# A change to a kernel

A Trainium2 kernel in raw Bass. Each change is traced through the code before it is run; then its result is given, and at the end why.

## The reference

~~~python
import numpy as np
import jax
import jax.numpy as jnp
def _softmax(x, axis=-1):
    return jax.nn.softmax(x, axis=axis)
def _gelu(x):
    return jax.nn.gelu(x, approximate=True)
def _silu(x):
    return jax.nn.silu(x)
def _sigmoid(x):
    return jax.nn.sigmoid(x)
def _layernorm(x, axis=-1, eps=1e-05):
    m = jnp.mean(x, axis=axis, keepdims=True)
    v = jnp.var(x, axis=axis, keepdims=True)
    return (x - m) / jnp.sqrt(v + eps)
def _scatter_add(tgt, idx, src, axis=0):
    return tgt.at[idx].add(src)
def _segment_sum(src, seg, n):
    return jax.ops.segment_sum(src, seg, n)
kernel_name = 'mk_rec_standalone_d1_rec_r8_7e6605'
def setup_inputs(seed: int=0):
    np.random.seed(seed)
    _w = jnp.asarray
    def _rec_inputs():
        import jax
        import jax.numpy as jnp
        _rk = jax.random.key(seed)
        r_emb_inputs = 7.22013e-05 + 1.00017 * jax.random.normal(jax.random.fold_in(_rk, 1), (2048, 16, 256), jnp.float32)
        return r_emb_inputs
    r_emb_inputs = _rec_inputs()
    def _L0_rec_setup():
        import jax, jax.numpy as jnp
        import numpy as np
        NUM_FIELDS = 16
        EMBED = 256
        BATCH = 256
        NUM_PAIRS = NUM_FIELDS * (NUM_FIELDS - 1) // 2
        key = jax.random.key(seed)
        k1, k2, k3 = jax.random.split(key, 3)
        emb_inputs = jax.random.normal(k1, (BATCH, NUM_FIELDS, EMBED), dtype=jnp.float32)
        bound = 1.0 / np.sqrt(NUM_PAIRS)
        weight = jax.random.uniform(k2, (NUM_PAIRS, EMBED, EMBED), dtype=jnp.float32, minval=-bound, maxval=bound)
        bias = jax.random.uniform(k3, (NUM_PAIRS, EMBED), dtype=jnp.float32, minval=-bound, maxval=bound)
        return {'emb_inputs': emb_inputs, 'weight': weight, 'bias': bias}
    _L0_rec_all = _L0_rec_setup()
    _L0_rec_in = {k: v for k, v in _L0_rec_all.items() if k in ('weight', 'bias')}
    del _L0_rec_all
    return {'r_emb_inputs': r_emb_inputs, 'L0_rec_weight': _L0_rec_in['weight'], 'L0_rec_bias': _L0_rec_in['bias']}
def reference(r_emb_inputs, L0_rec_weight, L0_rec_bias):
    import jax
    import jax.numpy as jnp
    def _L0_rec_ref(emb_inputs, weight, bias):
        import jax, jax.numpy as jnp
        import numpy as np
        NUM_FIELDS = 16
        EMBED = 256
        BATCH = 256
        NUM_PAIRS = NUM_FIELDS * (NUM_FIELDS - 1) // 2
        row_idx, col_idx = np.triu_indices(NUM_FIELDS, k=1)
        p = emb_inputs[:, row_idx]
        q = emb_inputs[:, col_idx]
        out = jnp.einsum('bpe,pef->bpf', p, weight) * q + bias
        return out
    y = _L0_rec_ref(r_emb_inputs, L0_rec_weight, L0_rec_bias)
    return y
_drawn_inputs = setup_inputs
def setup_inputs(seed=0):
    import zlib
    import numpy as np
    out = dict(_drawn_inputs(seed))
    spreads = {}
    factors = {}
    for name, (base, spread) in spreads.items():
        noise = np.random.default_rng([zlib.crc32(name.encode()), seed]).standard_normal(out[name].shape)
        drawn = base * np.exp(spread * noise) if base else spread * noise
        out[name] = jnp.asarray(drawn.astype(out[name].dtype))
    for name, factor in factors.items():
        out[name] = (out[name] * factor).astype(out[name].dtype)
    return out
~~~

## The kernel

This version passes the check below.

~~~python
from contextlib import ExitStack
import concourse.bass as bass
from concourse import mybir
F32 = mybir.dt.float32
F32R = mybir.dt.float32r
ALU = mybir.AluOpType
ACTF = mybir.ActivationFunctionType
P = 128
FIELDS = 16
EMBED = 256
BATCH = 2048
PAIRS = FIELDS * (FIELDS - 1) // 2
BLOCKS = 2
COLS = BATCH // BLOCKS
CHUNKS = EMBED // P
BANK = 512
TILES = COLS // BANK
PLACES = FIELDS - 2
STAGES = 14
RAWS = 6
WARMERS = 20
HI, LO = 0, 1
PRODUCTS = ((HI, HI), (HI, LO), (LO, HI))
ROWS = FIELDS - 1
A12, A21, A11, A22 = 0, 1, 2, 3
PLAIN_BLOCK = ((1, 0), (0, 1))
W_A12, W_S3, W_S4, W_A22, W_A11, W_S1, W_S2 = range(7)
T1, T2, T3, T4 = 0, 1, 2, 3
CHAIN, C12_BANK, C11_BANK, C22_BANK = (0, 2), (1, 3), 4, 5
SUMS = -1
SHARE = {15: 10, 14: 9, 13: 8, 12: 8, 11: 7, 10: 6, 9: 6, 8: 5, 7: 4, 6: 3, 5: 2}
FIRST_FACTORS = [FIELDS - 3, FIELDS - 2] + list(range(FIELDS - 4, -1, -1))
START = FIRST_FACTORS[0]
def row_field(row):
    return FIRST_FACTORS[row % ROWS]
class Unit:
    def __init__(self, n, blk, i, j):
        self.n, self.blk, self.i, self.j = n, blk, i, j
        self.pair = i * (2 * FIELDS - 1 - i) // 2 + j - i - 1
        self.turn = None
        self.raw = None
        self.plain_before = None
class Half:
    def __init__(self, unit, m, banks, h):
        self.unit, self.m, self.banks = unit, m, banks
        self.count = CHUNKS * unit.n + m
        self.h = h
        self.before = None
        self.next = None
        self.strassens = 0
class Turn:
    def __init__(self, n, row, k, length):
        self.n, self.row, self.k, self.length = n, row, k, length
        self.a = self.b = None
        self.halves = []
        self.h = None
        self.h_c11 = None
        self.next = self.prior = None
        self.opens = False
    @property
    def left(self):
        return self.length - 1 - self.k
def second_factors(row):
    i = row_field(row)
    if i == START:
        return list(range(i + 1, FIELDS))
    if i == 1:
        return list(range(FIELDS - 2, 1, -1)) + [FIELDS - 1]
    if i == 0:
        return [13, 15, 12, 11, 10, 9, 8, 7, 1, 14, 6, 5, 4, 3, 2]
    return list(range(FIELDS - 1, i, -1))
def halves_by_turn(row):
    pairs = FIELDS - 1 - row_field(row)
    share = SHARE.get(pairs, 0)
    if not share:
        return [(False, CHUNKS)] * pairs
    trail = [(False, CHUNKS)] if row == BLOCKS * ROWS - 1 else []
    while CHUNKS * (pairs - share - len(trail)) < share:
        share -= 1
    halves = CHUNKS * (pairs - share)
    halves -= CHUNKS * len(trail)
    lead = []
    while halves > 2 * share:
        lead.append((False, CHUNKS))
        halves -= CHUNKS
    counts = [1] * share
    for k in [share - 1, 0] + list(range(share - 2, 0, -1)):
        counts[k] += sum(counts) < halves
    return lead + [(True, c) for c in counts] + trail
def all_turns():
    turns, half = [], 0
    pending, last_in, unit, previous = None, {}, None, None
    plains, strassens, weights = [], [], []
    for row in range(BLOCKS * ROWS):
        blk, i = row // ROWS, row_field(row)
        seconds = second_factors(row)
        plan = halves_by_turn(row)
        first = True
        for k, (with_a, count) in enumerate(plan):
            turn = Turn(len(turns), row, k, len(plan))
            turn.b = pending
            if with_a:
                turn.a = pending = Unit(len(strassens), blk, i, seconds.pop(0))
                pending.turn = turn.n + 1
                pending.plain_before = last_in.get(pending.n % 2)
                strassens.append(pending)
                weights.append(pending)
                turn.opens, first = first, False
            else:
                pending = None
            if turn.b:
                turn.h, turn.h_c11 = half, half + 3
                half += 4
            elif turn.a:
                turn.h_c11 = half
                half += 2
            for _ in range(count):
                m = 0 if unit is None else 1
                if m == 0:
                    unit = Unit(len(plains), blk, i, seconds.pop(0))
                    plains.append(unit)
                    weights.append(unit)
                banks = SUMS if with_a or m == 1 else len(strassens) % 2
                this = Half(unit, m, banks, half)
                this.before, this.strassens = last_in.get(banks), len(strassens)
                last_in[banks] = this
                if previous:
                    previous.next = this
                previous = this
                half += 2
                turn.halves.append(this)
                unit.turn = turn.n
                if m == 1:
                    unit = None
            if turns:
                turn.prior, turns[-1].next = turns[-1], turn
            turns.append(turn)
    for number, u in enumerate(weights):
        u.raw = number
    return turns, plains, strassens, weights
TURNS, PLAIN, STRASSEN, WEIGHTS = all_turns()
UNIT_OF = {(u.blk, u.i, u.j): u for u in WEIGHTS}
LAST_TURN = {t.row: t for t in TURNS if t.left == 0}
FIRST_TURN = {t.row: t for t in TURNS if t.k == 0}
LAST_STRASSEN = {t.row: t.a for t in TURNS if t.a}
TROWS = sorted(LAST_STRASSEN)
def place(blk, f, again=0):
    if f == 1:
        f = 13 if again else 15
    elif f == 0:
        f = 14
    if blk == 1:
        f = {13: 12, 12: 13, 14: 11, 11: 14}.get(f, f)
    return f - 2
def first_key(row):
    return (row // ROWS, row_field(row), 0)
def second_key(u):
    again = u.j == 1 or (u.j == 15 and u.i <= 1) or (u.j == 14 and u.i == 0)
    return (u.blk, u.j, int(again))
def all_loads():
    loads = {t.n: [] for t in TURNS}
    def behind(blk, i, j, key):
        u = UNIT_OF[blk, i, j]
        loads[u.turn + 1].append((key, u))
    for blk in range(BLOCKS):
        rows = range(ROWS * blk, ROWS * (blk + 1))
        for row in rows[1:-2]:
            i = row_field(row + 2)
            if 2 <= i < (12 if blk == 0 else 11):
                loads[FIRST_TURN[row].n].append(((blk, i, 0), None if blk == 0 else UNIT_OF[0, 0, i]))
        behind(blk, 2, 15, (blk, 1, 0))
        loads[FIRST_TURN[rows[-2]].n].append(((blk, 15, 1), None))
        behind(blk, 1, 14, (blk, 0, 0))
        loads[FIRST_TURN[rows[-1]].n].append(((blk, 14, 1), None))
        behind(blk, 0, 13, (blk, 1, 1))
    behind(0, 0, 15, (1, 15, 0))
    behind(0, 0, 12, (1, 13, 0))
    behind(0, 0, 11, (1, 14, 0))
    behind(0, 0, 1, (1, 12, 0))
    behind(0, 0, 14, (1, 11, 0))
    return loads
FIRST_LOADS = [(0, 14, 0), (0, 15, 0), (0, 12, 0)]
LOADS = all_loads()
def all_landings():
    counts, landings = [0] * PLACES, {}
    for key in FIRST_LOADS + [key for t in TURNS for key, _ in LOADS[t.n]]:
        counts[place(*key)] += 1 if key in FIRST_LOADS else CHUNKS * TILES
        landings[key] = counts[place(*key)]
    return landings
def loads_in(turn):
    quarters = []
    for key, u in LOADS[turn.prior.n] if turn.prior else []:
        if not urgent(key):
            quarters.append((key, None, 1))
    for key, u in LOADS[turn.n]:
        quarters.append((key, u, 0))
        if urgent(key):
            quarters.append((key, None, 1))
    return quarters
def urgent(key):
    return key in ((0, 1, 0), (0, 0, 0), (1, 13, 0), (1, 1, 0), (1, 0, 0))
LANDINGS = all_landings()
def rounds_next(turn):
    if turn.row + 1 == BLOCKS * ROWS:
        return False
    if turn.row not in LAST_STRASSEN:
        return turn.left == (2 if turn.length == 4 else 0)
    late = {0: 4, 1: 4, START: 2}.get(row_field(turn.row + 1), 5)
    return turn.left == {3: 2, 4: 3, 5: 4}.get(turn.length, late)
def lowers_next(turn, t):
    if turn.row not in LAST_STRASSEN:
        return rounds_next(turn)
    behind = turn.prior if t == 0 or lowers_both(turn) else turn.prior.prior
    return behind.row == turn.row and rounds_next(behind)
def lowers_both(turn):
    return turn.row not in LAST_STRASSEN or turn.length <= 5 or row_field(turn.row + 1) in (0, 1, START)
def prepares(turn):
    return [half.next for half in turn.halves if half.next and half.next.count >= 2]
def has_t(row):
    return row in LAST_STRASSEN
def sums_t1_t3(turn):
    return has_t(turn.row + 1) and turn.left == {3: 1, 4: 1}.get(turn.length, 2)
def sums_t2_t4(turn):
    return has_t(turn.row + 1) and turn.left == {3: 0}.get(turn.length, 1)
def next_has_t(turn):
    return turn.left == 0 and has_t(turn.row + 1)
def all_stores():
    counts, holder, freed_by = [0] * STAGES, [None] * STAGES, {}
    for t in TURNS:
        tiles = [(t.h, 2), (t.h + 2, 1)] if t.b else []
        tiles += [(t.h_c11, 1)] if t.a else []
        for h, length in tiles + [(half.h, 2) for half in t.halves]:
            freed_by[h] = sorted({holder[(h + k) % STAGES] for k in range(length)} - {None})
            counts[h % STAGES] += 1
            for k in range(length):
                holder[(h + k) % STAGES] = (h % STAGES, counts[h % STAGES])
    return counts, freed_by
STORES, FREED_BY = all_stores()
def interaction_kernel(nc, xt, wt, bt, out):
    with ExitStack() as ctx:
        def sbuf(name, shape, dtype):
            return ctx.enter_context(nc.sbuf_tensor(name, shape, dtype))
        def sem(name):
            return ctx.enter_context(nc.semaphore(name))
        fields = sbuf("fields", [P, PLACES, CHUNKS, COLS], F32)
        x_split = sbuf("x_split", [P, 2, 2, CHUNKS, COLS], F32R)
        t_raw = sbuf("t_raw", [P, 4, BANK], F32)
        t_split = sbuf("t_split", [P, 2, 4, BANK], F32R)
        raw = sbuf("raw", [P, RAWS, 4, P], F32)
        s_raw = sbuf("s_raw", [P, 2, P], F32)
        w_plain = sbuf("w_plain", [P, 2, CHUNKS, 2, P], F32R)
        w_strassen = sbuf("w_strassen", [P, 2, 7, P], F32R)
        biases = sbuf("biases", [P, PAIRS * CHUNKS], F32)
        staged = sbuf("staged", [P, STAGES, BANK], F32)
        p5 = sbuf("p5", [P, BANK], F32)
        sums = ctx.enter_context(nc.psum_tensor("sums", [P, COLS], F32))
        parts = ctx.enter_context(nc.psum_tensor("parts", [P, 6, BANK], F32))
        landed = [sem(f"landed_{s}") for s in range(PLACES)]
        first_landed = [sem(f"first_landed_{t}") for t in range(TILES)]
        raw_landed = [sem(f"raw_landed_{b}") for b in range(RAWS)]
        bias_landed = sem("bias_landed")
        zeroed = sem("zeroed")
        x_hi_ready = sem("x_hi_ready")
        x_lo_ready = sem("x_lo_ready")
        t_summed = [sem(f"t{k + 1}_summed") for k in range(4)]
        t_hi_ready = [sem(f"t{k + 1}_hi_ready") for k in range(4)]
        t_lo_ready = [sem(f"t{k + 1}_lo_ready") for k in range(4)]
        w_hi_ready = sem("w_hi_ready")
        w_lo_ready = sem("w_lo_ready")
        s_summed = sem("s_summed")
        a11_hi_ready = sem("a11_hi_ready")
        a11_lo_ready = sem("a11_lo_ready")
        s12_hi_ready = sem("s12_hi_ready")
        s12_lo_ready = sem("s12_lo_ready")
        a12_hi_ready = sem("a12_hi_ready")
        a12_lo_ready = sem("a12_lo_ready")
        a22_hi_ready = sem("a22_hi_ready")
        a22_lo_ready = sem("a22_lo_ready")
        plain_done = sem("plain_done")
        p1_done = sem("p1_done")
        p2_done = sem("p2_done")
        p3_done = sem("p3_done")
        p4_done = sem("p4_done")
        p5_done = sem("p5_done")
        p6_done = sem("p6_done")
        p7_done = sem("p7_done")
        copied = sem("copied")
        c12_added = sem("c12_added")
        c22_added = sem("c22_added")
        multiplied = sem("multiplied")
        s_multiplied = sem("s_multiplied")
        biased = sem("biased")
        s_biased = sem("s_biased")
        stored = [sem(f"stored_{s}") for s in range(STAGES)]
        x_cols = xt.rearrange("n (c p) b -> p n c b", p=P)
        out_cols = out.rearrange("n (c p) b -> p n c b", p=P)
        def tile(t):
            return slice(BANK * t, BANK * (t + 1))
        def block_tile(blk, t):
            return slice(COLS * blk + BANK * t, COLS * blk + BANK * (t + 1))
        def block_cols(blk):
            return slice(COLS * blk, COLS * (blk + 1))
        def two_stages(h):
            return staged[:, h % STAGES:h % STAGES + TILES].rearrange("p t b -> p (t b)")
        def one_stage(h):
            return staged[:, h % STAGES]
        def bias(u, m):
            return biases[:, CHUNKS * u.pair + m:CHUNKS * u.pair + m + 1]
        def raw_of(u):
            return raw[:, u.raw % RAWS]
        block = ctx.enter_context(nc.Block())
        @block.sync
        def _(sp):
            def load_weights(q):
                u = WEIGHTS[q]
                sp.dma_start(raw_of(u), wt[:, u.pair]).then_inc(raw_landed[q % RAWS], 16)
            def load_behind_plain(u):
                if u.raw + RAWS < len(WEIGHTS):
                    sp.wait_ge(w_lo_ready, CHUNKS * (u.n + 1))
                    load_weights(u.raw + RAWS)
            def load_behind_strassen(u):
                if u.raw + RAWS < len(WEIGHTS):
                    sp.wait_ge(a22_lo_ready, u.n + 1)
                    load_weights(u.raw + RAWS)
            def load_first(key):
                blk, f, _ = key
                sp.dma_start(fields[:, place(*key)], x_cols[:, f, :, block_cols(blk)]).then_inc(landed[place(*key)], 16)
            def store_plain(half):
                sp.wait_ge(biased, half.count + 1)
                u = half.unit
                sp.dma_start(out_cols[:, u.pair, half.m, block_cols(u.blk)], two_stages(half.h)
                             ).then_inc(stored[half.h % STAGES], 16)
            def store_c11(s, h):
                sp.wait_ge(s_biased, 3 * s.n + 1)
                sp.dma_start(out_cols[:, s.pair, 0, block_tile(s.blk, 0)], one_stage(h)).then_inc(stored[h % STAGES], 16)
            def store_c12(s, h):
                sp.wait_ge(s_biased, 3 * s.n + 2)
                sp.dma_start(out_cols[:, s.pair, 0, block_tile(s.blk, 1)], one_stage(h)).then_inc(stored[h % STAGES], 16)
            def store_c2(s, h):
                sp.wait_ge(s_biased, 3 * s.n + 3)
                sp.dma_start(out_cols[:, s.pair, 1, block_cols(s.blk)], two_stages(h)).then_inc(stored[h % STAGES], 16)
            def load_field(key, behind, c):
                blk, f, again = key
                if c == 0:
                    if behind in PLAIN:
                        sp.wait_ge(multiplied, CHUNKS * (behind.n + 1))
                    elif behind:
                        sp.wait_ge(s_multiplied, 4 * (behind.n + 1))
                    elif again:
                        row = ROWS * blk + ROWS - (2 if f == 15 else 1)
                        sp.wait_ge(x_lo_ready, TILES * (row + 1))
                        for k in range(4):
                            sp.wait_ge(t_summed[k], TROWS.index(row) + 1)
                for t in range(TILES):
                    sp.dma_start(fields[:, place(*key), c, tile(t)], x_cols[:, f, c, block_tile(blk, t)]
                                 ).then_inc(landed[place(*key)], 16)
            load_weights(0)
            for t in range(TILES):
                sp.dma_start(fields[:, place(0, START), :, tile(t)], x_cols[:, START, :, tile(t)]
                             ).then_inc(first_landed[t], 16)
            load_weights(1)
            load_first(FIRST_LOADS[0])
            sp.dma_start(biases[:], bt).then_inc(bias_landed, 16)
            load_weights(2)
            load_first(FIRST_LOADS[1])
            load_weights(3)
            load_first(FIRST_LOADS[2])
            load_weights(4)
            load_weights(5)
            load_behind_plain(PLAIN[0])
            for turn in TURNS:
                a, b = turn.a, turn.b
                if turn.prior:
                    store_plain(turn.prior.halves[-1])
                if b:
                    store_c11(b, turn.prior.h_c11)
                early = len(turn.halves) == 1
                if early and b:
                    store_c12(b, turn.h + 2)
                for half in prepares(turn):
                    if half.m == 1:
                        load_behind_plain(half.unit)
                if not early:
                    store_plain(turn.halves[0])
                    if b:
                        store_c12(b, turn.h + 2)
                for key, behind, c in loads_in(turn):
                    load_field(key, behind, c)
                if a:
                    load_behind_strassen(a)
                if b:
                    store_c2(b, turn.h)
            store_plain(TURNS[-1].halves[-1])
            for h in range(STAGES):
                sp.wait_ge(stored[h], 16 * STORES[h])
        @block.tensor
        def _(pe):
            def plain(turn, half, t):
                u, m = half.unit, half.m
                if t == 0:
                    pe.wait_ge(w_lo_ready, half.count + 1)
                    if half.before:
                        pe.wait_ge(multiplied, half.before.count + 1)
                    if half.banks != SUMS and half.strassens >= 2:
                        pe.wait_ge(s_multiplied, 4 * (half.strassens - 1))
                if turn.k == 0 and half is turn.halves[0]:
                    pe.wait_ge(x_lo_ready, TILES * turn.row + t + 1)
                bank = sums[:, tile(t)] if half.banks == SUMS else parts[:, TILES * half.banks + t]
                for c in range(CHUNKS):
                    for w, x in PRODUCTS:
                        mm = pe.matmul(bank, w_plain[:, w, m, PLAIN_BLOCK[m][c]],
                                       x_split[:, turn.row % 2, x, c, tile(t)],
                                       start=(c == 0 and w == HI and x == HI), stop=(c == CHUNKS - 1 and w == LO))
                if t == TILES - 1:
                    mm.then_inc(plain_done, 1)
            def product(bank, weights, samples, opens, closes, done):
                for w, x in PRODUCTS:
                    mm = pe.matmul(parts[:, bank], w_strassen[:, w, weights], samples(x),
                                   start=(opens and w == HI and x == HI), stop=(closes and w == LO),
                                   skip_group_check=True)
                mm.then_inc(done, 1)
            def t_part(k):
                return lambda x: t_split[:, x, k]
            def x_part(u, c, t):
                row = TURNS[u.turn - 1].row
                return lambda x: x_split[:, row % 2, x, c, tile(t)]
            def wait_t(u, k):
                turn = TURNS[u.turn - 1]
                if turn.opens:
                    pe.wait_ge(t_lo_ready[k], TROWS.index(turn.row) + 1)
            def product_1(turn, a):
                pe.wait_ge(a11_lo_ready, a.n + 1)
                if turn.k == 0:
                    pe.wait_ge(x_lo_ready, TILES * turn.row + 1)
                if a.n >= 2:
                    pe.wait_ge(s_multiplied, 4 * (a.n - 1))
                if a.plain_before:
                    pe.wait_ge(multiplied, a.plain_before.count + 1)
                product(CHAIN[a.n % 2], W_A11, x_part(a, 0, 0), True, False, p1_done)
            def product_5(a):
                pe.wait_ge(s12_lo_ready, a.n + 1)
                wait_t(a, T1)
                product(C12_BANK[a.n % 2], W_S1, t_part(T1), True, False, p5_done)
            def product_6(a):
                wait_t(a, T2)
                pe.wait_ge(copied, 2 * a.n + 1)
                product(CHAIN[a.n % 2], W_S2, t_part(T2), False, False, p6_done)
            def product_2(a):
                pe.wait_ge(a12_lo_ready, a.n + 1)
                product(C11_BANK, W_A12, x_part(a, 1, 0), False, True, p2_done)
            def product_7(b):
                pe.wait_ge(a12_lo_ready, b.n + 1)
                wait_t(b, T3)
                pe.wait_ge(c12_added, b.n + 1)
                product(CHAIN[b.n % 2], W_S3, t_part(T3), False, False, p7_done)
            def product_3(b):
                product(C12_BANK[b.n % 2], W_S4, x_part(b, 1, 1), False, True, p3_done)
            def product_4(b):
                pe.wait_ge(a22_lo_ready, b.n + 1)
                wait_t(b, T4)
                pe.wait_ge(c22_added, b.n + 1)
                product(CHAIN[b.n % 2], W_A22, t_part(T4), False, True, p4_done)
            pe.wait_ge(zeroed, 1)
            for _ in range(WARMERS):
                pe.matmul(parts[:, C11_BANK], t_split[:, HI, 0, 0:P], t_split[:, HI, 0], start=True, stop=True)
            for turn in TURNS:
                a, b = turn.a, turn.b
                if b:
                    product_7(b)
                if a is None:
                    plain(turn, turn.halves[0], 0)
                    plain(turn, turn.halves[0], 1)
                    if b:
                        product_3(b)
                        product_4(b)
                    plain(turn, turn.halves[1], 0)
                    plain(turn, turn.halves[1], 1)
                    continue
                product_1(turn, a)
                if len(turn.halves) == 2:
                    if b:
                        product_3(b)
                    plain(turn, turn.halves[0], 0)
                    plain(turn, turn.halves[0], 1)
                    product_5(a)
                    product_6(a)
                    if b:
                        product_4(b)
                    plain(turn, turn.halves[1], 0)
                    plain(turn, turn.halves[1], 1)
                else:
                    if b:
                        product_3(b)
                    product_5(a)
                    plain(turn, turn.halves[0], 0)
                    product_6(a)
                    if b:
                        product_4(b)
                    plain(turn, turn.halves[0], 1)
                product_2(a)
        @block.scalar
        def _(act):
            def wait_raw(u):
                act.wait_ge(raw_landed[u.raw % RAWS], 16 * (u.raw // RAWS + 1))
            def round_weights(half):
                wait_raw(half.unit)
                if half.count >= 2:
                    act.wait_ge(plain_done, half.count - 1)
                nc.scalar.copy(w_plain[:, HI, half.m], raw_of(half.unit)[:, half.m::2]).then_inc(w_hi_ready, 1)
            def round_a11(s):
                wait_raw(s)
                if s.n > 0:
                    act.wait_ge(p1_done, s.n)
                nc.scalar.copy(w_strassen[:, HI, W_A11], raw_of(s)[:, A11]).then_inc(a11_hi_ready, 1)
            def round_s12(s):
                act.wait_ge(s_summed, 4 * s.n + 3)
                if s.n > 0:
                    act.wait_ge(p6_done, s.n)
                nc.scalar.copy(w_strassen[:, HI, W_S1:W_S2 + 1], s_raw[:]).then_inc(s12_hi_ready, 1)
            def round_a12(s):
                act.wait_ge(s_summed, 4 * s.n + 4)
                if s.n > 0:
                    act.wait_ge(p3_done, s.n)
                nc.scalar.copy(w_strassen[:, HI, W_A12:W_S4 + 1], raw_of(s)[:, A12:A11 + 1]).then_inc(a12_hi_ready, 1)
            def round_a22(s):
                if s.n > 0:
                    act.wait_ge(p4_done, s.n)
                nc.scalar.copy(w_strassen[:, HI, W_A22], raw_of(s)[:, A22]).then_inc(a22_hi_ready, 1)
            def round_row(row, t):
                if row >= 2:
                    act.wait_ge(plain_done, LAST_TURN[row - 2].halves[-1].count + 1)
                    if row - 2 in LAST_STRASSEN:
                        act.wait_ge(p3_done, LAST_STRASSEN[row - 2].n + 1)
                key = first_key(row)
                if row == 0:
                    act.wait_ge(first_landed[t], 16)
                else:
                    act.wait_ge(landed[place(*key)], 16 * LANDINGS[key])
                nc.scalar.copy(x_split[:, row % 2, HI, :, tile(t)], fields[:, place(*key), :, tile(t)]
                               ).then_inc(x_hi_ready, 1)
            def round_t(row, k):
                n = TROWS.index(row)
                act.wait_ge(t_summed[k], n + 1)
                if n > 0:
                    act.wait_ge({T1: p5_done, T2: p6_done, T3: p7_done, T4: p4_done}[k],
                                LAST_STRASSEN[TROWS[n - 1]].n + 1)
                nc.scalar.copy(t_split[:, HI, k], t_raw[:, k]).then_inc(t_hi_ready[k], 1)
            def copy_p1(s):
                act.wait_ge(p1_done, s.n + 1)
                if s.n > 0:
                    act.wait_ge(s_multiplied, 4 * (s.n - 1) + 1)
                nc.scalar.copy(parts[:, C11_BANK], parts[:, CHAIN[s.n % 2]]).then_inc(copied, 1)
            def copy_p5(s):
                act.wait_ge(p5_done, s.n + 1)
                if s.n > 0:
                    act.wait_ge(c22_added, s.n)
                nc.scalar.copy(p5[:], parts[:, C12_BANK[s.n % 2]]).then_inc(copied, 1)
            def add_plain_bias(half):
                if half.count == 0:
                    act.wait_ge(bias_landed, 16)
                act.wait_ge(multiplied, half.count + 1)
                nc.scalar.activation(two_stages(half.h), two_stages(half.h), ACTF.Identity, bias=bias(half.unit, half.m)
                                     ).then_inc(biased, 1)
            def add_c11_bias(s, h):
                act.wait_ge(s_multiplied, 4 * s.n + 1)
                nc.scalar.activation(one_stage(h), one_stage(h), ACTF.Identity, bias=bias(s, 0)).then_inc(s_biased, 1)
            def add_c12_bias(s, h):
                act.wait_ge(s_multiplied, 4 * s.n + 3)
                nc.scalar.activation(one_stage(h), one_stage(h), ACTF.Identity, bias=bias(s, 0)).then_inc(s_biased, 1)
            def add_c2_bias(s, h):
                act.wait_ge(s_multiplied, 4 * s.n + 4)
                nc.scalar.activation(two_stages(h), two_stages(h), ACTF.Identity, bias=bias(s, 1)).then_inc(s_biased, 1)
            round_weights(TURNS[0].halves[0])
            round_row(0, 0)
            round_row(0, 1)
            round_weights(TURNS[0].halves[1])
            for turn in TURNS:
                a, b = turn.a, turn.b
                coming = turn.next.a if turn.next else None
                ready = prepares(turn)
                if len(ready) == 2:
                    round_weights(ready[0])
                if turn.prior:
                    add_plain_bias(turn.prior.halves[-1])
                if a:
                    copy_p1(a)
                if turn.k == 0 and has_t(turn.row):
                    round_t(turn.row, T3)
                early = len(turn.halves) == 1
                if early:
                    round_a12(a)
                    copy_p5(a)
                if b:
                    add_c11_bias(b, turn.prior.h_c11)
                if early and b:
                    add_c12_bias(b, turn.h + 2)
                if coming:
                    round_a11(coming)
                if early and ready:
                    round_weights(ready[-1])
                if a and not early:
                    round_a12(a)
                    copy_p5(a)
                if ready and not early:
                    round_weights(ready[-1])
                if next_has_t(turn):
                    round_t(turn.row + 1, T1)
                if coming:
                    round_s12(coming)
                if next_has_t(turn):
                    round_t(turn.row + 1, T2)
                if a:
                    round_a22(a)
                if turn.k == 0 and has_t(turn.row):
                    round_t(turn.row, T4)
                if rounds_next(turn):
                    round_row(turn.row + 1, 0)
                    if a is None:
                        round_row(turn.row + 1, 1)
                if not early:
                    add_plain_bias(turn.halves[0])
                    if b:
                        add_c12_bias(b, turn.h + 2)
                if b:
                    add_c2_bias(b, turn.h)
                if rounds_next(turn) and a:
                    round_row(turn.row + 1, 1)
            add_plain_bias(TURNS[-1].halves[-1])
        @block.gpsimd
        def _(pool):
            def low_weights(half):
                pool.wait_ge(w_hi_ready, half.count + 1)
                nc.gpsimd.tensor_tensor(w_plain[:, LO, half.m], raw_of(half.unit)[:, half.m::2],
                                        w_plain[:, HI, half.m].bitcast(F32), ALU.subtract).then_inc(w_lo_ready, 1)
            def sum_s1_s3_s2(s):
                w = raw_of(s)
                pool.wait_ge(raw_landed[s.raw % RAWS], 16 * (s.raw // RAWS + 1))
                if s.n > 0:
                    pool.wait_ge(s12_lo_ready, s.n)
                nc.gpsimd.tensor_tensor(s_raw[:, 0], w[:, A21], w[:, A22], ALU.add).then_inc(s_summed, 1)
                pool.wait_ge(s_summed, 4 * s.n + 1)
                nc.gpsimd.tensor_tensor(w[:, A21], w[:, A11], w[:, A21], ALU.subtract).then_inc(s_summed, 1)
                nc.gpsimd.tensor_tensor(s_raw[:, 1], s_raw[:, 0], w[:, A11], ALU.subtract).then_inc(s_summed, 1)
            def sum_s4(s):
                pool.wait_ge(s_summed, 4 * s.n + 3)
                pool.wait_ge(a11_lo_ready, s.n + 1)
                nc.gpsimd.tensor_tensor(raw_of(s)[:, A11], raw_of(s)[:, A12], s_raw[:, 1], ALU.subtract
                                        ).then_inc(s_summed, 1)
            def low_a11(s):
                pool.wait_ge(a11_hi_ready, s.n + 1)
                nc.gpsimd.tensor_tensor(w_strassen[:, LO, W_A11], raw_of(s)[:, A11],
                                        w_strassen[:, HI, W_A11].bitcast(F32), ALU.subtract).then_inc(a11_lo_ready, 1)
            def low_s12(s):
                pool.wait_ge(s12_hi_ready, s.n + 1)
                nc.gpsimd.tensor_tensor(w_strassen[:, LO, W_S1:W_S2 + 1], s_raw[:],
                                        w_strassen[:, HI, W_S1:W_S2 + 1].bitcast(F32), ALU.subtract
                                        ).then_inc(s12_lo_ready, 1)
            def low_a12(s):
                pool.wait_ge(a12_hi_ready, s.n + 1)
                nc.gpsimd.tensor_tensor(w_strassen[:, LO, W_A12:W_S4 + 1], raw_of(s)[:, A12:A11 + 1],
                                        w_strassen[:, HI, W_A12:W_S4 + 1].bitcast(F32), ALU.subtract
                                        ).then_inc(a12_lo_ready, 1)
            def low_a22(s):
                pool.wait_ge(a22_hi_ready, s.n + 1)
                nc.gpsimd.tensor_tensor(w_strassen[:, LO, W_A22], raw_of(s)[:, A22],
                                        w_strassen[:, HI, W_A22].bitcast(F32), ALU.subtract).then_inc(a22_lo_ready, 1)
            low_weights(TURNS[0].halves[0])
            low_weights(TURNS[0].halves[1])
            for turn in TURNS:
                a, b = turn.a, turn.b
                coming = turn.next.a if turn.next else None
                ready = prepares(turn)
                if len(ready) == 2:
                    low_weights(ready[0])
                if coming:
                    sum_s1_s3_s2(coming)
                early = len(turn.halves) == 1
                if early:
                    low_a12(a)
                if coming:
                    low_a11(coming)
                if ready and early:
                    low_weights(ready[-1])
                if a and not early:
                    low_a12(a)
                if ready and not early:
                    low_weights(ready[-1])
                if coming:
                    low_s12(coming)
                if a:
                    low_a22(a)
                if coming:
                    sum_s4(coming)
        @block.vector
        def _(dve):
            def low_row(row, t):
                field = place(*first_key(row))
                dve.wait_ge(x_hi_ready, TILES * row + t + 1)
                nc.vector.tensor_tensor(x_split[:, row % 2, LO, :, tile(t)], fields[:, field, :, tile(t)],
                                        x_split[:, row % 2, HI, :, tile(t)].bitcast(F32), ALU.subtract
                                        ).then_inc(x_lo_ready, 1)
            def low_t(row, k):
                dve.wait_ge(t_hi_ready[k], TROWS.index(row) + 1)
                nc.vector.tensor_tensor(t_split[:, LO, k], t_raw[:, k], t_split[:, HI, k].bitcast(F32), ALU.subtract
                                        ).then_inc(t_lo_ready[k], 1)
            def sum_t(row, k, one, other):
                n = TROWS.index(row)
                if n > 0:
                    dve.wait_ge(t_lo_ready[k], n)
                nc.vector.tensor_tensor(t_raw[:, k], one, other, ALU.subtract).then_inc(t_summed[k], 1)
            def sum_t1_t3(row):
                field = place(*first_key(row))
                dve.wait_ge(x_hi_ready, TILES * (row + 1))
                sum_t(row, T1, fields[:, field, 0, tile(1)], fields[:, field, 0, tile(0)])
                sum_t(row, T3, fields[:, field, 1, tile(1)], fields[:, field, 0, tile(1)])
            def sum_t2_t4(row):
                field, n = place(*first_key(row)), TROWS.index(row)
                dve.wait_ge(t_summed[T1], n + 1)
                sum_t(row, T2, fields[:, field, 1, tile(1)], t_raw[:, T1])
                dve.wait_ge(t_summed[T2], n + 1)
                sum_t(row, T4, fields[:, field, 1, tile(0)], t_raw[:, T2])
            def free_stages(h):
                for slot, count in FREED_BY[h]:
                    dve.wait_ge(stored[slot], 16 * count)
            def wait_second(u):
                key = second_key(u)
                if key in LANDINGS:
                    dve.wait_ge(landed[place(*key)], 16 * LANDINGS[key])
            def multiply(half):
                u, m = half.unit, half.m
                wait_second(u)
                free_stages(half.h)
                dve.wait_ge(plain_done, half.count + 1)
                done = sums[:]
                if half.banks != SUMS:
                    done = parts[:, TILES * half.banks:TILES * (half.banks + 1)].rearrange("p t b -> p (t b)")
                nc.vector.tensor_tensor(two_stages(half.h), done, fields[:, place(*second_key(u)), m], ALU.mult
                                        ).then_inc(multiplied, 1)
            def multiply_part(s, bank, m, t, h):
                nc.vector.tensor_tensor(one_stage(h), parts[:, bank], fields[:, place(*second_key(s)), m, tile(t)],
                                        ALU.mult).then_inc(s_multiplied, 1)
            def multiply_c11(s, h):
                wait_second(s)
                free_stages(h)
                dve.wait_ge(p2_done, s.n + 1)
                multiply_part(s, C11_BANK, 0, 0, h)
            def multiply_c22(s, h):
                free_stages(h)
                dve.wait_ge(p7_done, s.n + 1)
                if s.n > 0:
                    dve.wait_ge(s_multiplied, 4 * (s.n - 1) + 2)
                nc.vector.tensor_tensor(parts[:, C22_BANK], parts[:, CHAIN[s.n % 2]], p5[:], ALU.add
                                        ).then_inc(c22_added, 1)
                dve.wait_ge(c22_added, s.n + 1)
                multiply_part(s, C22_BANK, 1, 1, h + 1)
            def multiply_c12(s, h):
                free_stages(h)
                dve.wait_ge(p3_done, s.n + 1)
                multiply_part(s, C12_BANK[s.n % 2], 0, 1, h)
            def multiply_c21(s, h):
                dve.wait_ge(p4_done, s.n + 1)
                multiply_part(s, CHAIN[s.n % 2], 1, 0, h)
            def add_c12(s):
                dve.wait_ge(copied, 2 * s.n + 2)
                dve.wait_ge(p6_done, s.n + 1)
                nc.vector.tensor_tensor(parts[:, C12_BANK[s.n % 2]], parts[:, CHAIN[s.n % 2]], p5[:], ALU.add
                                        ).then_inc(c12_added, 1)
            def prepare_row(turn):
                if lowers_next(turn, 0):
                    low_row(turn.row + 1, 0)
                if lowers_next(turn, 1) and not (lowers_both(turn) and has_t(turn.row)):
                    low_row(turn.row + 1, 1)
                if sums_t1_t3(turn):
                    sum_t1_t3(turn.row + 1)
                if sums_t2_t4(turn) and not sums_t1_t3(turn):
                    sum_t2_t4(turn.row + 1)
            def prepare_row_late(turn):
                if lowers_next(turn, 1) and lowers_both(turn) and has_t(turn.row):
                    low_row(turn.row + 1, 1)
                if sums_t2_t4(turn) and sums_t1_t3(turn):
                    sum_t2_t4(turn.row + 1)
            nc.vector.memset(t_split[:, HI, 0].bitcast(F32), 0.0).then_inc(zeroed, 1)
            low_row(0, 0)
            low_row(0, 1)
            for turn in TURNS:
                a, b = turn.a, turn.b
                early = len(turn.halves) == 1
                if b:
                    multiply_c22(b, turn.h)
                    if early:
                        multiply_c12(b, turn.h + 2)
                if turn.k == 0 and has_t(turn.row):
                    low_t(turn.row, T3)
                if early:
                    prepare_row(turn)
                else:
                    multiply(turn.halves[0])
                    if b:
                        multiply_c12(b, turn.h + 2)
                if a:
                    add_c12(a)
                if b:
                    multiply_c21(b, turn.h)
                if not early:
                    prepare_row(turn)
                if next_has_t(turn):
                    low_t(turn.row + 1, T1)
                multiply(turn.halves[-1])
                if a:
                    multiply_c11(a, turn.h_c11)
                prepare_row_late(turn)
                if next_has_t(turn):
                    low_t(turn.row + 1, T2)
                if turn.k == 0 and has_t(turn.row):
                    low_t(turn.row, T4)
def kernel(r_emb_inputs, L0_rec_weight, L0_rec_bias):
    import numpy as np
    import concourse.bacc as bacc
    from concourse.bass_utils import run_bass_kernel_spmd
    x = np.asarray(r_emb_inputs)
    w = np.asarray(L0_rec_weight)
    b = np.asarray(L0_rec_bias)
    blocks = w.reshape(PAIRS, CHUNKS, P, CHUNKS, P)
    arrays = {
        "xt": np.ascontiguousarray(x.transpose(1, 2, 0)),
        "wt": np.ascontiguousarray(np.stack([blocks[:, 1, :, 0], blocks[:, 0, :, 1], blocks[:, 0, :, 0],
                                             blocks[:, 1, :, 1]], axis=2).transpose(1, 0, 2, 3)),
        "bt": np.ascontiguousarray(b.reshape(PAIRS * CHUNKS, P).T),
    }
    nc = bacc.Bacc("TRN2", target_bir_lowering=False, num_devices=1, dynamic_dma_scratch_size=256)
    aps = [nc.dram_tensor(name, a.shape, F32, kind="ExternalInput").ap() for name, a in arrays.items()]
    out = nc.dram_tensor("out", (PAIRS, EMBED, BATCH), F32, kind="ExternalOutput").ap()
    interaction_kernel(nc, *aps, out)
    result = run_bass_kernel_spmd(nc, [arrays], core_ids=[0]).results[0]["out"]
    return np.ascontiguousarray(result.transpose(2, 0, 1))
~~~

## The check

Each version is built for the chip and then run in the instruction-level simulator with its race detector on. The run must end, and the outputs must be finite and agree with the reference within bounds. A version can fail by a data race, a semaphore race, a deadlock, NaN or inf, wrong values, a read of memory that it has not written, or a refusal by the build. The simulator fills memory that was never written with NaN and refuses most reads of bytes that still belong to an earlier tile. The race detector takes semaphore waits and drains, with what follows from them, as order. Queue order serves between TensorE's matmuls and transposes, except in the row-tile case below; on another engine it does not order a compute instruction's write after an earlier compute instruction's read, whatever the distance. It also counts as data races, when nothing orders them, two engines on one PSUM bank and 32-partition quadrant, reads included; two matmuls from different row tiles of one tiling mode into one bank and quadrant; and two Pool instructions in which different Q7 cores both read or both write the same 16 partitions, the cores being counted from each operand's start partition. A wait on an engine's compute instruction covers its earlier compute instructions. Most reads of SBUF or PSUM bytes last written under another tensor's name are refused, padding included.

## Change 1, to the kernel above

~~~diff
--- before.py
+++ after.py
@@ -664,6 +664,22 @@
                 pool.wait_ge(a22_hi_ready, s.n + 1)
                 nc.gpsimd.tensor_tensor(w_strassen[:, LO, W_A22], raw_of(s)[:, A22],
                                         w_strassen[:, HI, W_A22].bitcast(F32), ALU.subtract).then_inc(a22_lo_ready, 1)
+            def sum_t(row, k, one, other):
+                n = TROWS.index(row)
+                if n > 0:
+                    pool.wait_ge(t_lo_ready[k], n)
+                nc.gpsimd.tensor_tensor(t_raw[:, k], one, other, ALU.subtract).then_inc(t_summed[k], 1)
+            def sum_t1_t3(row):
+                field = place(*first_key(row))
+                pool.wait_ge(x_hi_ready, TILES * (row + 1))
+                sum_t(row, T1, fields[:, field, 0, tile(1)], fields[:, field, 0, tile(0)])
+                sum_t(row, T3, fields[:, field, 1, tile(1)], fields[:, field, 0, tile(1)])
+            def sum_t2_t4(row):
+                field, n = place(*first_key(row)), TROWS.index(row)
+                pool.wait_ge(t_summed[T1], n + 1)
+                sum_t(row, T2, fields[:, field, 1, tile(1)], t_raw[:, T1])
+                pool.wait_ge(t_summed[T2], n + 1)
+                sum_t(row, T4, fields[:, field, 1, tile(0)], t_raw[:, T2])
             low_weights(TURNS[0].halves[0])
             low_weights(TURNS[0].halves[1])
             for turn in TURNS:
@@ -687,6 +703,10 @@
                     low_weights(ready[-1])
                 if coming:
                     low_s12(coming)
+                if sums_t1_t3(turn):
+                    sum_t1_t3(turn.row + 1)
+                if sums_t2_t4(turn):
+                    sum_t2_t4(turn.row + 1)
                 if a:
                     low_a22(a)
                 if coming:
@@ -703,22 +723,6 @@
                 dve.wait_ge(t_hi_ready[k], TROWS.index(row) + 1)
                 nc.vector.tensor_tensor(t_split[:, LO, k], t_raw[:, k], t_split[:, HI, k].bitcast(F32), ALU.subtract
                                         ).then_inc(t_lo_ready[k], 1)
-            def sum_t(row, k, one, other):
-                n = TROWS.index(row)
-                if n > 0:
-                    dve.wait_ge(t_lo_ready[k], n)
-                nc.vector.tensor_tensor(t_raw[:, k], one, other, ALU.subtract).then_inc(t_summed[k], 1)
-            def sum_t1_t3(row):
-                field = place(*first_key(row))
-                dve.wait_ge(x_hi_ready, TILES * (row + 1))
-                sum_t(row, T1, fields[:, field, 0, tile(1)], fields[:, field, 0, tile(0)])
-                sum_t(row, T3, fields[:, field, 1, tile(1)], fields[:, field, 0, tile(1)])
-            def sum_t2_t4(row):
-                field, n = place(*first_key(row)), TROWS.index(row)
-                dve.wait_ge(t_summed[T1], n + 1)
-                sum_t(row, T2, fields[:, field, 1, tile(1)], t_raw[:, T1])
-                dve.wait_ge(t_summed[T2], n + 1)
-                sum_t(row, T4, fields[:, field, 1, tile(0)], t_raw[:, T2])
             def free_stages(h):
                 for slot, count in FREED_BY[h]:
                     dve.wait_ge(stored[slot], 16 * count)
@@ -770,15 +774,9 @@
                     low_row(turn.row + 1, 0)
                 if lowers_next(turn, 1) and not (lowers_both(turn) and has_t(turn.row)):
                     low_row(turn.row + 1, 1)
-                if sums_t1_t3(turn):
-                    sum_t1_t3(turn.row + 1)
-                if sums_t2_t4(turn) and not sums_t1_t3(turn):
-                    sum_t2_t4(turn.row + 1)
             def prepare_row_late(turn):
                 if lowers_next(turn, 1) and lowers_both(turn) and has_t(turn.row):
                     low_row(turn.row + 1, 1)
-                if sums_t2_t4(turn) and sums_t1_t3(turn):
-                    sum_t2_t4(turn.row + 1)
             nc.vector.memset(t_split[:, HI, 0].bitcast(F32), 0.0).then_inc(zeroed, 1)
             low_row(0, 0)
             low_row(0, 1)
~~~

### Trace

1. The diff, hunk by hunk.
- Hunk 1 (Pool helpers): `sum_t`, `sum_t1_t3`, `sum_t2_t4` now issue `nc.gpsimd.tensor_tensor`. They touch `fields` and `t_raw`, wait on `x_hi_ready`, `t_lo_ready[k]`, `t_summed`, and increment `t_summed[k]`.
- Hunk 2 (Pool turn loop): the two calls go between `low_s12(coming)` and `low_a22(a)`.
- Hunk 3 (DVE helpers): the three DVE versions vanish.
- Hunk 4 (`prepare_row`, `prepare_row_late`): the DVE calls vanish; the `low_row` calls stay.

2. Legality of hunk 1. Operands are F32 SBUF slices, such as `fields[:, field, 0, tile(1)]` and `t_raw[:, k]`, [128, 512]. The Trainium skill's GPSIMD page bars PSUM from this engine, and none is named. All operands start at partition 0, so core k always touches partitions 16k to 16k+15; no two cores meet on one partition. No allocation grows. Closed.

3. Do the Pool sums read landed fields? `sum_t1_t3` waits `x_hi_ready >= TILES * (row + 1)`, both tiles of that row. ACT increments it only after `act.wait_ge(landed[place(*key)], 16 * LANDINGS[key])`. `sum_t2_t4` follows in the Pool queue behind that wait. Closed by that chain.

4. Reads after writes inside Pool. T2 reads `t_raw[:, T1]` behind `pool.wait_ge(t_summed[T1], n + 1)`; T4 reads T2 behind the `t_summed[T2]` wait. The skill warns that consecutive Pool instructions are not a barrier between Q7 cores; here each core reads its own partitions, and these waits are the order that the race detector takes.

5. Writes after reads on `t_raw`. The next row's write waits `t_lo_ready[k] >= n`. DVE's `low_t` increments that after waiting `t_hi_ready[k]`, so both the ACT read and the DVE read are covered. Two Pool readers remain.
- Old T2 reading T1, against new T1: Pool itself waited `t_summed[T2]` before T4, so the read is finished.
- Old T4 reading T2, against new T2: new `sum_t2_t4` waits `t_summed[T1] >= n+1`, whose increment is by a later Pool instruction than old T4, and a wait covers earlier ones.
Both hazards are ordered.

6. Readers of `t_raw` on other engines. ACT `round_t` waits `t_summed[k] >= n + 1`, now a cross-engine wait. DVE `low_t` waits `t_hi_ready[k]`, which follows that ACT read, so Pool's write reaches DVE transitively. T1 is also the tile zeroed at the start in `t_split`: does ACT's first write there still follow the DVE memset? ACT has already waited `multiplied` in `add_plain_bias` for earlier turns, which covers the memset; the warm-up matmuls precede `plain_done` waits. Closed.

7. Do DMA overwrites of `fields` still wait for these reads, which formerly sat on DVE?
- `(blk, 15, 1)` replaces field 1 in place 13, and `(blk, 14, 1)` replaces field 0. Both wait all four `t_summed[k] >= TROWS.index(row) + 1`, now Pool's increments, so T1 to T4 are covered.
- `(1, i, 0)` for i = 2..10 goes over `(0, i, 0)` behind unit (0, 0, i) in row 14. Tightest is i = 2 (row 12): its sums run in row 11, and DVE's `low_t(row, T4)` in row 12's first turn waits on ACT, which waits on Pool. T1 to T3 go through their own `t_hi_ready`. The DVE multiply in row 14 comes later, so `multiplied` or `s_multiplied` covers them.
- The replaced first factors 11 to 14 have no T row: `SHARE` begins at 5 pairs, i = 10.
- `(0, 1, 0)` goes over field 15 and `(1, 15, 0)` over `(0, 15, 1)`, second factors only; field 1's sums in place 13 were waited for before `(0, 15, 1)`.
No unordered overwrite.

8. Does DVE need the removed waits? They were `x_hi_ready`, `t_lo_ready` and `t_summed`. `low_row` keeps its own `x_hi_ready` wait, `low_t` its `t_hi_ready`. Could the self-waits have ordered a DVE write after a DVE read? `add_c12` writes `C12_BANK` after `p6_done`, behind product 1's `s_multiplied` wait at 4*(n-1). `multiply_c22` waits `s_multiplied` at 4*(n-1)+2 before rewriting `C22_BANK`. `staged` slots wait `stored`. The `t_split` LO writes follow ACT's `p5_done`/`p6_done`/`p7_done`/`p4_done` waits. None leaned on the removed lines.

9. Deadlock, first T row. Row 2 (i = 11) has 4 pairs and length 4, so both sum conditions hold at left 1, T1/T3 first. `rounds_next` is left 2 and `a is None`, so ACT rounds both tiles a turn earlier. n = 0, so no `t_lo_ready` wait.

10. Deadlock, short T rows. Row 3 (i = 10) has 5 pairs, share 2: one lead turn and two Strassen turns, length 3. Row 4 (i = 9) has 6 pairs, share 3, length 3. Rounding is at k = 0, T1/T3 sums at k = 1, T2/T4 at k = 2.
- At k = 1 with n = 1 or more, T1's `t_lo_ready` came from the previous row's last turn and T3's from DVE k = 0. `x_hi_ready` comes from ACT at the end of k = 0.
- At k = 2, T4's `t_lo_ready` came from the end of DVE k = 0. ACT's round for it needs `p4_done` of the previous row's last Strassen, made in PE k = 0 from Pool's `low_a22` of the turn before.
- Same-turn crossing at k = 2: ACT does `round_t` T1, `round_s12(coming)`, `round_t` T2, `round_a22(a)`. Pool does `low_s12(coming)`, T2 and T4, `low_a22(a)`. ACT's T2 waits for Pool's T2, which lies after only `low_s12`; Pool's `low_a22` waits for ACT's later A22. The orders agree.

11. Does ACT or DVE at the end of turn n-1 need Pool work of turn n? ACT `round_a12(a)` needs `s_summed` 4n+4, from Pool's `sum_s4` a turn earlier still. `round_s12(coming)` needs 4n+3 from Pool's own turn n-1. DVE `multiply(turn.halves[-1])` needs `w_lo_ready` from `prepares`, in the same turn or before; `multiply_c11` needs `low_a12`, same turn. So Pool's new waits look only backward.

12. Longer rows: T1/T3 sums at left 2, T2/T4 at left 1, rounding at left 4 or 5; more slack. Entering block 1's i = 10, n = 11: the lows waited for are those of row 14's k = 0 and earlier. Row 29 has no successor T row, so nothing is issued. SP's `t_summed` waits in rows 13 and 14 need sums from rows 12 and 13, earlier on Pool. No cycle appears.

13. Semaphores: each `t_summed[k]` has Pool as its only incrementer, once per T row, up to 22. Value n+1 is met by one increment only. The arithmetic is the same F32 subtract with the same operands, so values hold.

14. Weighing: no fault was found. The riskiest new access is Pool's read of a first factor against the DMA that reuses its place; `sp.wait_ge(t_summed[k], TROWS.index(row) + 1)` closes the near case and the `low_t` chain the far one. The next risk, Pool stalling on `x_hi_ready` before `low_a22(a)`, is closed by rounding a turn earlier. The forecast is a pass.

Verdict before the run: it passes the check (chance of passing: 93 in 100).

### Result

The version passed the check. It also gave the right result on a Trainium2 chip.

## Why change 1 passed

A near version deadlocked:

~~~text
DeadlockException: Deadlock detected!
simulate(): machine quiescent with 7 timeline(s) still parked — deadlock:
  Core 0: ACT waits for PL, PL waits for ACT.
  Core 0: ACT is stuck at I-9416 (EventSemaphore, just before kernel.py:547): t2_summed (Sem127) is 1 and must be >= 2. PL I-13950 (TensorTensor, kernel.py:671) would add 1, but comes 4 instructions after I-13944, where PL is stuck; 20 more instructions would add to it.
  Core 0: PL is stuck at I-13944 (TensorTensor, kernel.py:665): a22_hi_ready (Sem147) is 1 and must be >= 2. ACT I-9419 (TensorCopy, kernel.py:528) would add 1, but comes 2 instructions after I-9416, where ACT is stuck; 133 more instructions would add to it.
[cut]
~~~

From that version to this one:

~~~diff
--- before.py
+++ after.py
@@ -704,12 +704,12 @@
                 if coming:
                     low_s12(coming)
+                if sums_t1_t3(turn):
+                    sum_t1_t3(turn.row + 1)
+                if sums_t2_t4(turn):
+                    sum_t2_t4(turn.row + 1)
                 if a:
                     low_a22(a)
                 if coming:
                     sum_s4(coming)
-                if sums_t1_t3(turn):
-                    sum_t1_t3(turn.row + 1)
-                if sums_t2_t4(turn):
-                    sum_t2_t4(turn.row + 1)
         @block.vector
         def _(dve):
~~~

The tightest place is the last turn of a three-turn T row. There `sums_t2_t4(turn)` holds at `turn.left` 0, the same turn in which ACT, in program order, runs `round_s12(coming)`, `round_t(turn.row + 1, T2)`, then `round_a22(a)`. Pool must therefore produce T2 before `low_a22(a)`, whose `pool.wait_ge(a22_hi_ready, s.n + 1)` waits for that later `round_a22`. This version issues `sum_t2_t4(turn.row + 1)` after `low_s12(coming)` and before `low_a22(a)`, so the two queues agree.

The near version has the sums after `low_a22` and `sum_s4`. Its message shows the crossing: ACT at I-9416 needs t2_summed >= 2, due from PL I-13950; PL is stuck at I-13944 on a22_hi_ready >= 2, due from ACT I-9419, behind I-9416. The value 2 fits row 4 (field 10, length 3) preparing row 5. The preceding T row escaped because row 3 has four turns, sums at left 1, and no Strassen unit `a`.

The rule is from the message and the code: a queue stuck on a wait never reaches the increment behind it. The moved reads stay ordered behind their producers by `x_hi_ready` and `t_summed`, the last also guarding SP's second loads of fields 15 and 14.

The trace in hindsight. Step 10 decided it: "ACT's T2 waits for Pool's T2, which lies after only `low_s12`" is the order whose reverse deadlocked.

False steps, none changing the cause:
- Step 6, "now a cross-engine wait": ACT's `round_t` wait on `t_summed[k]` was cross-engine before too, with DVE as the producer; only the producer changed.
- Step 9, "Row 2 (i = 11)": `FIRST_FACTORS` begins 13, 14, 12, 11, 10, so field 11 is row 3.
- Step 10, "Row 3 (i = 10)" and "Row 4 (i = 9)": these are rows 4 and 5.
- Step 12, "T1/T3 sums at left 2" and "rounding at left 4 or 5" for longer rows: a four-turn T row such as row 6 sums all four at left 1 and rounds at left 3; row 14 rounds at left 2.

The pass settles the doubts about deadlock and ordering in the simulator; the separate chip run gave the right result.

To carry over. When sums move to another in-order queue, compare the order of waits and increments on that queue with the consumer queue's order in the shortest rows, where both fall in one turn.
